# A change to a kernel

A Trainium2 kernel in raw Bass for eight cores. Each change is traced through the code before it is run; then its result is given, and at the end why.

## The inputs

From the reference program:

~~~python
kernel_name = 'mk_sandwich_d1_jaxref_2048_7a04d7'
def setup_inputs(seed: int = 0):
    np.random.seed(seed)
    _w = jnp.asarray
    def _L0_attn_setup():
        import jax, jax.numpy as jnp
        import numpy as np
        import math
        D_MODEL = 2048
        NUM_HEADS = 16
        D_K = D_MODEL // NUM_HEADS
        SEQ_LEN = 2048
        THETA = 10000.0
        BATCH = 2
        def _rope(t):
            S = t.shape[-2]
            dk = t.shape[-1]
            inv_freq = jnp.exp(-math.log(THETA) * jnp.arange(0, dk, 2, dtype=jnp.float32) / dk)
            pos = jnp.arange(S, dtype=jnp.float32)
            freqs = pos[:, None] * inv_freq[None, :]
            cos = jnp.cos(freqs)
            sin = jnp.sin(freqs)
            t1 = t[..., ::2]
            t2 = t[..., 1::2]
            rot = jnp.stack([t1 * cos - t2 * sin, t1 * sin + t2 * cos], axis=-1)
            return rot.reshape(t.shape)
        key = jax.random.key(seed)
        ks = jax.random.split(key, 5)
        std = (2.0 / (D_MODEL + D_MODEL)) ** 0.5
        return {'x': jax.random.normal(ks[0], (BATCH, SEQ_LEN, D_MODEL), dtype=jnp.float32), 'Wq': jax.random.normal(ks[1], (D_MODEL, D_MODEL), dtype=jnp.float32) * std, 'Wk': jax.random.normal(ks[2], (D_MODEL, D_MODEL), dtype=jnp.float32) * std, 'Wv': jax.random.normal(ks[3], (D_MODEL, D_MODEL), dtype=jnp.float32) * std, 'Wo': jax.random.normal(ks[4], (D_MODEL, D_MODEL), dtype=jnp.float32) * std}
    _L0_attn_in = _L0_attn_setup()
    def _L0_ffn_setup():
        import jax, jax.numpy as jnp
        import numpy as np
        HIDDEN = 2048
        INTER = 5632
        B, S = (2, 2048)
        def _ternary(key, shape):
            return jax.random.randint(key, shape, -1, 2).astype(jnp.float32)
        key = jax.random.key(seed)
        ks = jax.random.split(key, 7)
        x = jax.random.normal(ks[0], (B, S, HIDDEN), dtype=jnp.float32)
        gate_w = _ternary(ks[1], (INTER, HIDDEN))
        up_w = _ternary(ks[2], (INTER, HIDDEN))
        down_w = _ternary(ks[3], (HIDDEN, INTER))
        gate_s = jax.random.uniform(ks[4], (INTER,), minval=0.01, maxval=0.1, dtype=jnp.float32)
        up_s = jax.random.uniform(ks[5], (INTER,), minval=0.01, maxval=0.1, dtype=jnp.float32)
        down_s = jax.random.uniform(ks[6], (HIDDEN,), minval=0.01, maxval=0.1, dtype=jnp.float32)
        return {'x': x, 'gate_w': gate_w, 'up_w': up_w, 'down_w': down_w, 'gate_s': gate_s, 'up_s': up_s, 'down_s': down_s}
    _L0_ffn_in = _L0_ffn_setup()
    _d = {
        "L0_attn_x": _L0_attn_in["x"],
        "L0_attn_Wq": _L0_attn_in["Wq"],
        "L0_attn_Wk": _L0_attn_in["Wk"],
        "L0_attn_Wv": _L0_attn_in["Wv"],
        "L0_attn_Wo": _L0_attn_in["Wo"],
        "L0_ffn_gate_w": _L0_ffn_in["gate_w"],
        "L0_ffn_up_w": _L0_ffn_in["up_w"],
        "L0_ffn_down_w": _L0_ffn_in["down_w"],
        "L0_ffn_gate_s": _L0_ffn_in["gate_s"],
        "L0_ffn_up_s": _L0_ffn_in["up_s"],
        "L0_ffn_down_s": _L0_ffn_in["down_s"],
    }
    _x0 = _d["L0_attn_x"]
    _d["L0_attn_x"] = jax.random.normal(jax.random.fold_in(jax.random.key(seed), 1), (2, 4096, 2048), dtype=_x0.dtype)
    del _x0
    return _d
~~~

## The kernel

This version passes the check below. Parts that the changes do not touch are left out, as marked.

~~~python
import math
from contextlib import ExitStack
import numpy as np
import ml_dtypes
import concourse.bass as bass
import concourse.mybir as mybir
from concourse.bass_utils import run_bass_kernel_spmd
F32 = mybir.dt.float32
BF16 = mybir.dt.bfloat16
AF = mybir.ActivationFunctionType
ALU = mybir.AluOpType
B, S, D, H, DK, I = 2, 4096, 2048, 16, 128, 5632
DC = D // 128
# ... lines 14 to 20 stand in the diff
KIB = 1024
def bcast_ap(t, nrep, ncols):
    return bass.AP(t, 0, [[ncols, 128], [0, nrep], [1, ncols]])
class Chain:
    def __init__(self, engine, sem):
        self.engine = engine
        self.sem = sem
        self.n = 0
    def step(self, instruction):
        instruction.then_inc(self.sem, 1)
        self.n += 1
        self.engine.wait_ge(self.sem, self.n)
def build_nc():
# ... lines 34 to 41 left out
    wd_h = nc.dram_tensor("wd", [4, NG, 128, 4, 512], F32, kind="ExternalInput").ap()
    gs_h = nc.dram_tensor("gs", [128, IB], F32, kind="ExternalInput").ap()
    us_h = nc.dram_tensor("us", [128, IB], F32, kind="ExternalInput").ap()
    ds_h = nc.dram_tensor("ds", [D], F32, kind="ExternalInput")
# ... lines 46 to 63 stand in the diff
        ident = e(nc.sbuf_tensor("ident_s", [128, 128], BF16))
# ... lines 65 to 71 stand in the diff
        wk_sb = at("wk_sb", [128, H, DC, 128], BF16, 0)
        xs = [at(f"xs{i}", [128, D], F32, 64 + 8 * i) for i in range(8)]
# ... lines 74 to 111 stand in the diff
        psC = e(nc.psum_tensor("psC", [128, 512], F32))
        psD = e(nc.psum_tensor("psD", [128, 512], F32))
        psE = e(nc.psum_tensor("psE", [128, 1024], F32))
# ... lines 115 to 120 stand in the diff
        xs_ld = [sem(f"xs_ld{i}") for i in range(8)]
        xt_ld = [sem(f"xt_ld{i}") for i in range(2)]
        vx_st = sem("vx_st")
# ... lines 124 to 126 left out
        x_tr = sem("x_tr")
        ln_cp = sem("ln_cp")
        lnq_st = sem("lnq_st")
        wk_ld = [sem(f"wk_ld{h}") for h in range(H)]
# ... lines 131 to 133 left out
        k_read = sem("k_read")
        k_rope = sem("k_rope")
        k_st = [sem(f"k_st{i}") for i in range(4)]
        v_mm = sem("v_mm")
        v_cp = sem("v_cp")
        v_st = [sem(f"v_st{i}") for i in range(4)]
        wq_ld = [sem(f"wq_ld{h}") for h in range(H)]
        lnq_ld = [sem(f"lnq_ld{i}") for i in range(2)]
        q_mm = sem("q_mm")
        q_read = sem("q_read")
        q_rope = sem("q_rope")
        mask_ld = sem("mask_ld")
        ksb_ld = [sem(f"ksb_ld{i}") for i in range(2)]
        vsb_ld = [sem(f"vsb_ld{i}") for i in range(2)]
        sc_mm = sem("sc_mm")
# ... lines 149 to 159 stand in the diff
        o_stat = sem("o_stat")
        o_var = sem("o_var")
# ... lines 162 to 176 left out
        dw_ld = [sem(f"dw_ld{g}") for g in range(NG)]
# ... lines 178 to 182 left out
        d_root = sem("d_root")
        d_scale = sem("d_scale")
# ... lines 185 to 193 stand in the diff
        STEPS += [("K", 0, 0), ("S", 0, 6), ("N", 0, 5), ("T", 0, 4),
                  ("K", 0, 1), ("S", 0, 7), ("N", 0, 6), ("T", 0, 5),
                  ("K", 0, 2), ("N", 0, 7), ("T", 0, 6), ("K", 0, 3), ("T", 0, 7)]
        STEPS += [("R", 0, h) for h in range(4)]
# ... lines 198 to 209 left out
        for s in range(2, 7):
            n_pairs = 12 if s == 2 else 16
            for i in range(n_pairs):
                STEPS += [("V", s, i + 16 - n_pairs), ("K", s, i), ("R", s, i)]
                if i < 12:
# ... lines 215 to 223 stand in the diff
        with nc.Block() as block:
            @block.sync
            def _(sp):
# ... lines 227 to 229 left out
                sp.dma_start(out=ident[:], in_=ident_h).then_inc(scales_ld, 16)
                sp.dma_start(out=mask_sb[:], in_=mask_h).then_inc(mask_ld, 16)
                for i in range(1, 8):
                    sp.dma_start(out=xs[i][:], in_=xk_h[i]).then_inc(xs_ld[i], 16)
                for i in range(2):
                    sp.dma_start(out=tab[i][:], in_=rope_h[i]).then_inc(tab_ld[i], 16)
                ku = vu = 0
                for kind, s, i in STEPS:
# ... lines 238 to 240 left out
                    if kind == "T" and i % 4 == 3:
                        sp.wait_ge(ln_cp, 2 * i + 2)
                        sp.dma_start(out=lnq_scr[i // 4], in_=qst[i // 4 == 1][:]).then_inc(lnq_st, 16)
                    if kind == "R":
                        sp.wait_ge(k_rope, ku + 1)
                        sp.dma_start(out=k_scr[i, :, s * 512:(s + 1) * 512], in_=kout[ku % 4][:]
                                     ).then_inc(k_st[ku % 4], 16)
# ... lines 248 to 253 stand in the diff
                            sp.wait_ge(lnq_st, 16 * 2)
                            for j in range(2):
                                sp.dma_start(out=xt[j][:], in_=xk_h[8 + j]).then_inc(xt_ld[j], 16)
# ... lines 257 to 264 stand in the diff
                            sp.wait_ge(x_norm, 32)
                            for nt in range(2):
                                sp.dma_start(out=lnq[nt][:], in_=lnq_scr[4 * nt:4 * nt + 4].rearrange(
# ... lines 268 to 286 stand in the diff
                for t in range(8):
                    sp.wait_ge(x2_sum, 4 * t + 4)
# ... lines 289 to 292 left out
                sp.wait_ge(hdn_done, 2 * IB)
                sp.dma_start(out=x2s[0][:], in_=x2_scr[0]).then_inc(x2s_ld[0], 16)
                sp.dma_start(out=x2s[1][:], in_=x2_scr[1]).then_inc(x2s_ld[1], 16)
                for t in range(8):
                    sp.wait_ge(fin, t + 1)
                    sp.dma_start(out=out_h[t], in_=x2s[t % 2][:]).then_inc(out_st[t % 2], 16)
                    if t + 2 < 8:
                        sp.wait_ge(out_st[t % 2], 16 * (t // 2 + 1))
                        sp.dma_start(out=x2s[t % 2][:], in_=x2_scr[t + 2]).then_inc(x2s_ld[t % 2], 16)
                sp.wait_ge(out_st[0], 16 * 4)
# ... lines 303 to 324 stand in the diff
                        pool.wait_ge(u_mm, done + 1)
                    pool.dma_start(out=gsb[ib % 3][:], in_=wg_h[ib]).then_inc(gu_ld[ib % 3], 16)
                    pool.dma_start(out=usb[ib % 3][:], in_=wu_h[ib]).then_inc(gu_ld[ib % 3], 16)
# ... lines 328 to 332 left out
                pool.wait_ge(hdn_done, 2 * IB)
                for g in range(8, NG):
                    pool.dma_start(out=dsb[g][:], in_=wd_h[0, g]).then_inc(dw_ld[g], 16)
                for c in range(1, 4):
                    for g in range(NG):
                        pool.wait_ge(d_group, 8 * (NG * (c - 1) + g + 1))
# ... lines 339 to 345 stand in the diff
                    if kind == "T":
                        pair = 4 if i < 8 and i % 2 == 1 else 6
                        before = i - 2 if i <= 8 else i - 1
                        pe.wait_ge(x_norm, i + 1)
                        for half in range(2):
                            if before >= 0:
                                pe.wait_ge(ln_cp, 2 * before + half + 1)
# ... lines 353 to 357 left out
                            tr.then_inc(x_tr, 1)
                    if kind == "K":
                        if s == 0:
                            pe.wait_ge(wk_ld[i], 16)
                        if i == 0:
                            pe.wait_ge(ln_cp, 8 * (s + 1))
                        if ku >= 4:
                            pe.wait_ge(k_read, ku - 3)
                        for dc in range(DC):
                            mm = pe.matmul(bank[ku % 4], wk_sb[:, i, dc, :], lnT[s % 2][:, dc, :],
                                           start=dc == 0, stop=dc == DC - 1)
                        mm.then_inc(k_mm, 1)
                        ku += 1
                    if kind == "V":
# ... lines 372 to 374 left out
                        pe.wait_ge(ln_cp, max(2 * (4 * s + j + 1), 16))
                        if vu >= 2:
                            pe.wait_ge(v_cp, vu - 1)
                        for dc in range(DC):
                            mm = pe.matmul(bank[4 + vu % 2], lnT[s % 2][:, dc, 128 * j:128 * (j + 1)],
# ... lines 380 to 458 stand in the diff
                        b16 = bank[O_BANK[t % 2][2 + half]].bitcast(BF16)
                        for i in range(8):
                            f = 8 * half + i
                            tr = pe.transpose(b16[:, 128 * i:128 * (i + 1)], h2k[:, 128 * f:128 * (f + 1)],
                                              ident[:])
                        tr.then_inc(h2_tr, 1)
# ... lines 465 to 477 stand in the diff
                            pe.wait_ge(o_norm, 4 * (t - 1))
                        if t >= 2 and i >= 2:
                            pe.wait_ge(h2_cp, 2 * (t - 2) + i - 1)
                        for h in range(H):
                            mm = pe.matmul(bank[O_BANK[t % 2][i]], ctxT[t // 4][:, h, 128 * (t % 4):128 * (t % 4 + 1)],
                                           wos[c][:, h, :], start=h == 0, stop=h == H - 1)
                        mm.then_inc(o_mm, 1)
                    if t >= 1:
                        transposes(t - 1)
                for n, (ib, nt) in enumerate(UNITS):
                    if n == 2:
                        transposes(7)
                    if n < 4 or nt == 0:
                        pe.wait_ge(gu_ld[ib % 3], 32 * (ib // 3 + 1))
# ... lines 492 to 502 left out
                    for dc in range(DC):
                        mm = pe.matmul(bank[gb], gsb[ib % 3][:, dc, :], h2T[:, dc, nt * 512:(nt + 1) * 512],
                                       start=dc == 0, stop=dc == DC - 1)
                    mm.then_inc(g_mm, 1)
                    if n >= 4:
                        pe.wait_ge(hdn_done, n - 3)
                    for dc in range(DC):
                        mm = pe.matmul(bank[ub], usb[ib % 3][:, dc, :], h2T[:, dc, nt * 512:(nt + 1) * 512],
                                       start=dc == 0, stop=dc == DC - 1)
                    mm.then_inc(u_mm, 1)
# ... lines 513 to 519 stand in the diff
                for c in range(3):
                    for g in range(NG):
                        pe.wait_ge(dw_ld[g], 16 * (c + 1))
                        for t in range(8):
                            if c == 0 and g == 0 and t == 0:
                                pe.wait_ge(hdn_done, 2 * IB)
# ... lines 526 to 528 left out
                for t in range(8):
                    pe.wait_ge(d_ev, 8 * 2 + t + 1)
                    for g in range(NG):
                        if t == 0:
                            pe.wait_ge(dw_ld[g], 16 * 4)
# ... lines 534 to 540 stand in the diff
                    if kind == "S":
# ... lines 542 to 544 left out
                    if kind == "T":
                        pair = 4 if i < 8 and i % 2 == 1 else 6
                        s, j = divmod(i, 4)
                        if j == 0 and s >= 2:
                            act.wait_ge(lnq_st, 16 * s)
                        for half in range(2):
                            act.wait_ge(x_tr, 2 * i + half + 1)
                            rows = bank[pair + half].bitcast(BF16).rearrange("p (f c) -> p f c", f=8)
                            fs = slice(8 * half, 8 * half + 8)
                            act.copy(qst[s == 1][:, fs, 32 * j:32 * (j + 1)], rows[:, :, 0:32])
# ... lines 555 to 588 stand in the diff
                    act.wait_ge(o_scale, t + 1)
                    if t >= 1:
                        act.wait_ge(x2_st, 16 * t)
                    for i, c in enumerate((2, 3, 0, 1)):
                        act.activation(x2t[:, 512 * c:512 * (c + 1)], bank[O_BANK[t % 2][i]], AF.Identity,
                                       scale=rs[0][:, 0:1], bias=rs[0][:, 1:2]).then_inc(o_norm, 1)
                    act.wait_ge(x2_var, t + 1)
                    act.activation(rs[1][:, 0:1], mv[1][:, 1:2], AF.Sqrt, bias=epsb[:]).then_inc(x2_root, 1)
                    for half in range(2):
                        act.wait_ge(h2_tr, 2 * t + half + 1)
# ... lines 599 to 616 left out
            def _(dve):
                own = Chain(dve, v_own)
                dve.wait_ge(scales_ld, 48)
                def rotate(ps, table, out, read, done, n):
                    dve.tensor_tensor(t1[:], ps, table[:, 0, :], ALU.mult)
                    dve.tensor_tensor(t2[0:64, :], ps[64:128, :], table[0:64, 1, :], ALU.mult)
                    dve.tensor_tensor(t2[64:128, :], ps[0:64, :], table[64:128, 1, :], ALU.mult
                                      ).then_inc(read, 1)
                    dve.wait_ge(read, n + 1)
                    dve.tensor_add(out, t1[:], t2[:]).then_inc(done, 1)
                    dve.wait_ge(done, n + 1)
                ku = 0
                for kind, s, i in STEPS:
# ... lines 630 to 639 left out
                    if kind == "N":
                        dve.wait_ge(x_root, i + 1)
                        own.step(dve.reciprocal(rs[i % 2][:, 0:1], rs[i % 2][:, 0:1]))
                        if i >= 2:
                            dve.wait_ge(x_tr, 2 * i - (2 if i < 8 else 0))
                        dve.tensor_scalar(xbf[i % 2 if i < 8 else 0][:], x[:], mv[i % 2][:, 0:1], rs[i % 2][:, 0:1],
                                          ALU.subtract, ALU.mult).then_inc(x_norm, 1)
                    if kind == "R":
# ... lines 648 to 650 left out
                        if ku >= 4:
# ... lines 652 to 701 stand in the diff
                    return dve.scalar_tensor_tensor(rs[k][:, 1:2], mv[k][:, 0:1], -1.0, rs[k][:, 0:1],
                                                    ALU.mult, ALU.mult).then_inc(done, 1)
                for t in range(8):
# ... lines 705 to 721 left out
                    own.step(dve.reciprocal(rs[1][:, 0:1], rs[1][:, 0:1]))
                    if t >= 1:
                        dve.wait_ge(h2_tr, 2 * t)
# ... lines 725 to 735 stand in the diff
                for c in range(3):
                    for t in range(8):
                        dve.wait_ge(d_group, 8 * (NG * c + NG - 1) + t + 1)
# ... lines 739 to 743 left out
                for t in range(8):
                    dve.wait_ge(d_group, 8 * NG * 3 + NG * (t + 1))
                    vc = vd[:, t, 1536:2048]
                    dve.tensor_tensor(vc, bank[t], ds_bc[:, 1536:2048], ALU.mult).then_inc(d_ev, 1)
# ... lines 748 to 753 left out
                    dve.tensor_tensor(x2s[t % 2][:], x2s[t % 2][:], yd[:], ALU.add).then_inc(fin, 1)
    return nc
def _host_prep(inputs):
# ... lines 757 to 783 left out
    ident = np.eye(128, dtype=ml_dtypes.bfloat16)
# ... lines 785 to 791 left out
    for core in range(8):
        b, c = core // 4, core % 4
        qpos = (128 * np.arange(32)[:, None] + 32 * c + np.arange(32)[None, :]).reshape(-1)
        qpos_all.append((b, qpos))
        own = 32 * c + np.arange(32)
# ... lines 797 to 803 stand in the diff
            "wg": wg_t, "wu": wu_t, "wd": wd_t,
            "gs": gs_t, "us": us_t, "ds": ds, "ident": ident,
            "xn": np.ascontiguousarray(x[b][qpos].reshape(8, 128, D)),
# ... lines 807 to 815 left out
    for core in range(8):
# ... lines 817 to 820 left out
~~~

## The check

Each version is built for the chip and then run in the instruction-level simulator with its race detector on. The run must end, and the outputs must be finite and agree with the reference within bounds. A version can fail by a data race, a semaphore race, a deadlock, NaN or inf, wrong values, a read of memory that it has not written, or a refusal by the build. The simulator fills memory that was never written with NaN and refuses most reads of bytes that still belong to an earlier tile.

## Change 1, to the kernel above

~~~diff
--- before.py
+++ after.py
@@ -14,7 +14,7 @@
 IB = I // 128
 NG = IB // 4
 NQ = 1024
-NVX = 12
+NVX = 11
 NT = NQ // 512
 SCALE = 1.0 / math.sqrt(DK)
 EPS = 1e-5
@@ -46,18 +46,18 @@
     xn_h = nc.dram_tensor("xn", [8, 128, D], F32, kind="ExternalInput").ap()
     ident_h = nc.dram_tensor("ident", [128, 128], BF16, kind="ExternalInput").ap()
     rope_h = nc.dram_tensor("rope", [10, 128, 2, 512], F32, kind="ExternalInput").ap()
-    mask_h = nc.dram_tensor("mask", [128, 32], BF16, kind="ExternalInput").ap()
+    mask_h = nc.dram_tensor("mask", [128, 512], BF16, kind="ExternalInput").ap()
     out_h = nc.dram_tensor("out", [8, 128, D], F32, kind="ExternalOutput").ap()
     lnq_scr = nc.dram_tensor("lnq_scr", [8, 128, DC, 128], BF16).ap()
     k_scr = nc.dram_tensor("k_scr", [H, 128, S], BF16).ap()
-    v_scr = nc.dram_tensor("v_scr", [H // 2, 128, S // 128, 256], BF16).ap()
+    v_scr = nc.dram_tensor("v_scr", [H // 2, 128, S // 128, 258], BF16).ap()
     x2_scr = nc.dram_tensor("x2_scr", [8, 128, D], F32).ap()
     es = ExitStack()
     with es:
         e = es.enter_context
         def sem(name):
             return e(nc.semaphore(name))
-        ones_c = e(nc.sbuf_tensor("ones_c", [128, 128], BF16))
+        rc = e(nc.sbuf_tensor("rc", [128, 4], F32))
         epsb = e(nc.sbuf_tensor("epsb", [128, 1], F32))
         gs_sb = e(nc.sbuf_tensor("gs_sb", [128, IB], F32))
         us_sb = e(nc.sbuf_tensor("us_sb", [128, IB], F32))
@@ -65,7 +65,7 @@
         bst = [e(nc.sbuf_tensor(f"bst{i}", [128, 4, 6], F32)) for i in range(8)]
         mv = [e(nc.sbuf_tensor(f"mv{i}", [128, 2], F32)) for i in range(2)]
         rs = [e(nc.sbuf_tensor(f"rs{i}", [128, 2], F32)) for i in range(2)]
-        mask_sb = e(nc.sbuf_tensor("mask_sb", [128, 32], BF16))
+        mask_sb = e(nc.sbuf_tensor("mask_sb", [128, 512], BF16))
         area = 19 * KIB
         def at(name, shape, dtype, kib):
             return nc.alloc_sbuf_tensor_at(name, shape, dtype, offset=int(area + kib * KIB))
@@ -74,38 +74,38 @@
         wv_sb = at("wv_sb", [128, 4, DC, 512], BF16, 64)
         lnT = [at(f"lnT{i}", [128, DC, 512], BF16, 128 + 16 * i) for i in range(2)]
         xt = [at(f"xt{i}", [128, D], F32, 160 + 8 * i) for i in range(2)]
-        vx = [at(f"vx{i}", [128, 2, 256], BF16, 160 + i) for i in range(12)]
+        vx = [at(f"vx{i}", [128, 2, 258], BF16, 160 + i * 33 / 32) for i in range(NVX)]
         xbf = [at(f"xbf{i}", [128, D], BF16, 188 if i == 1 else 176) for i in range(2)]
         qst = [at(f"qst{i}", [128, DC, 128], BF16, 172 if i == 1 else 180) for i in range(2)]
         kout = [at(f"kout{i}", [128, 512], BF16, 184 + i) for i in range(4)]
-        vout = [at(f"vout{i}", [128, 2, 256], BF16, 188 + i) for i in range(4)]
-        tab = [at(f"tab{i}", [128, 2, 512], F32, 192 + 4 * i) for i in range(2)]
-        t1 = at("t1", [128, 512], F32, 200)
-        t2 = at("t2", [128, 512], F32, 202)
+        vout = [at(f"vout{i}", [128, 2, 258], BF16, 188 + i * 33 / 32) for i in range(4)]
+        tab = [at(f"tab{i}", [128, 2, 512], F32, 192.25 + 4 * i) for i in range(2)]
+        t1 = at("t1", [128, 512], F32, 200.25)
+        t2 = at("t2", [128, 512], F32, 202.25)
         wq_sb = at("wq_sb", [128, H, DC, 128], BF16, 0)
         lnq = [at(f"lnq{i}", [128, 4, DC, 128], BF16, 160 if i == 0 else 128) for i in range(2)]
-        qT = at("qT", [128, H, NQ], BF16, 64)
-        ctxT = [at(f"ctxT{i}", [128, H, 512], BF16, 128 if i == 0 else 176) for i in range(2)]
-        vsb = [at(f"vsb{i}", [128, S // 128, 256], BF16, 96 + 16 * i) for i in range(2)]
-        ksb = [at(f"ksb{i}", [128, S], BF16, 144 + 8 * i) for i in range(2)]
-        esb = [at(f"esb{i}", [128, 1024], BF16, 160 + 2 * i) for i in range(4)]
-        cs = at("cs", [128, 512], F32, 168)
-        dn = at("dn", [128, 512], F32, 170)
-        rr = at("rr", [128, 512], F32, 172)
+        ctxT = [at(f"ctxT{i}", [128, H, 512], BF16, 144 if i == 0 else 176) for i in range(2)]
+        vsb = [at(f"vsb{i}", [128, S // 128, 2, 129], BF16, 64 + 16.25 * i) for i in range(2)]
+        ksb = [at(f"ksb{i}", [128, S], BF16, 97 + 8 * i) for i in range(2)]
+        qT = [at(f"qT{i}", [128, NQ], BF16, 113 + 2 * i) for i in range(3)]
+        esb = [at(f"esb{i}", [128, 1024], BF16, 119 + 2 * i) for i in range(4)]
+        ctxk = [at(f"ctxk{i}", [128, 128], BF16, 127 + i / 4) for i in range(4)]
         wos = [at(f"wos{c}", [128, DC, 512], BF16, 16 * c) for c in range(4)]
         h2T = at("h2T", [128, DC, NQ], BF16, 64)
         xn = [at(f"xn{i}", [128, D], F32, 96 + 8 * i) for i in range(2)]
         x2t = at("x2t", [128, D], F32, 112)
         h2k = at("h2k", [128, D], BF16, 120)
         ds_bc = at("ds_bc", [128, D], F32, 192)
-        hdn = [at(f"hdn{i}", [128, IB // 2, NQ], BF16, 96 * i) for i in range(2)]
-        gsb = [at(f"gsb{i}", [128, DC, 128], BF16, 144 + 8 * i) for i in range(3)]
-        usb = [at(f"usb{i}", [128, DC, 128], BF16, 148 + 8 * i) for i in range(3)]
+        hdn_kib = [0, 8, 16, 24, 32, 40, 48, 56, 96, 104, 112]
+        hdn = [at(f"hdn{g}", [128, 4, NQ], BF16, hdn_kib[g]) for g in range(NG)]
+        gu_kib = [128, 136, 160]
+        gsb = [at(f"gsb{i}", [128, DC, 128], BF16, gu_kib[i]) for i in range(3)]
+        usb = [at(f"usb{i}", [128, DC, 128], BF16, gu_kib[i] + 4) for i in range(3)]
         gt = [at(f"gt{i}", [128, 512], BF16, 168 + i) for i in range(4)]
-        dw_kib = [44, 48, 52, 56, 60, 176, 180, 184, 188, 200, 140]
+        dw_kib = [120, 124, 144, 148, 152, 156, 172, 176, 180, 184, 188]
         dsb = [at(f"dsb{g}", [128, 4, 512], BF16, dw_kib[g]) for g in range(NG)]
         vd = at("vd", [128, 8, D], BF16, 64)
-        x2s = [at(f"x2s{i}", [128, D], F32, 144 + 8 * i) for i in range(2)]
+        x2s = [at(f"x2s{i}", [128, D], F32, 128 + 8 * i) for i in range(2)]
         yd = at("yd", [128, D], F32, 160)
         psA = e(nc.psum_tensor("psA", [128, 1024], F32))
         psB = e(nc.psum_tensor("psB", [128, 1024], F32))
@@ -115,6 +115,8 @@
         bank = [psA[:, 0:512], psA[:, 512:1024], psB[:, 0:512], psB[:, 512:1024],
                 psC[:], psD[:], psE[:, 0:512], psE[:, 512:1024]]
         ones_set = sem("ones_set")
+        vx_ones = sem("vx_ones")
+        vout_ones = sem("vout_ones")
         scales_ld = sem("scales_ld")
         v_own = sem("v_own")
         g_own = sem("g_own")
@@ -149,11 +151,9 @@
         exp_done = sem("exp_done")
         mask_done = sem("mask_done")
         av_mm = sem("av_mm")
-        den_cp = sem("den_cp")
+        ctx_tok = sem("ctx_tok")
+        c_tr = sem("c_tr")
         ctx_cp = sem("ctx_cp")
-        recip = sem("recip")
-        ctx0_done = sem("ctx0_done")
-        ctx1_done = sem("ctx1_done")
         wo_ld = [sem(f"wo_ld{c}") for c in range(4)]
         xn_ld = [sem(f"xn_ld{i}") for i in range(2)]
         o_mm = sem("o_mm")
@@ -185,9 +185,12 @@
         d_norm = sem("d_norm")
         fin = sem("fin")
         out_st = [sem(f"out_st{i}") for i in range(2)]
-        GROUPS = ([(kt, 1, 1024 - 32 * kt) for kt in range(16)]
-                  + [(kt, 2, 1024 - 32 * kt) for kt in range(16, 24, 2)] + [(24, 4, 256), (28, 4, 128)])
-        NGR = len(GROUPS)
+        PAIRS = [(t, kt) for t in range(8) for kt in range(4 * t + 4)]
+        NGR = len(PAIRS) // 8
+        ENDS = {(2 * (t + 1) * (t + 2) - 1) // 8: t for t in range(8)}
+        Q_PART = {0: (0, 0, 3), 1: (0, 3, 6), 2: (0, 6, 8), 3: (0, 8, 10), 4: (0, 10, 12), 5: (0, 12, 14),
+                  6: (0, 14, 16), 10: (1, 0, 4), 11: (1, 4, 8), 12: (1, 8, 12), 13: (1, 12, 16)}
+        Q_BANK = [7, 6, 4, 5]
         STEPS = [("S", 0, 0), ("S", 0, 1), ("N", 0, 0)]
         for t in range(2, 6):
             STEPS += [("S", 0, t), ("N", 0, t - 1), ("T", 0, t - 2)]
@@ -215,9 +218,9 @@
                     STEPS += [("SNT"[i % 3], s + 1, 4 * (s + 1) + i // 3)]
             for i in range(n_pairs, 16):
                 STEPS += [("K", s, i), ("R", s, i)]
+        STEPS += [("V", 7, i) for i in range(16)]
         for h in range(H):
             STEPS += [("K", 7, h), ("R", 7, h)]
-        STEPS += [("V", 7, i) for i in range(16)]
         O_BANK = [[2, 3, 0, 1], [6, 7, 4, 5]]
         UNITS = [(0, 0), (1, 0), (0, 1), (1, 1)] + [(ib, nt) for ib in range(2, IB) for nt in range(NT)]
         U_BANK = [(2, 3), (0, 1), (6, 7), (4, 5)]
@@ -248,6 +251,15 @@
                         ku += 1
                         if i == H - 1:
                             sp.dma_start(out=tab[s % 2][:], in_=rope_h[s + 2]).then_inc(tab_ld[s % 2], 16)
+                        if s == 7 and i == 3:
+                            sp.wait_ge(v_mm, 128)
+                            for j in range(4):
+                                sp.wait_ge(v_st[j], 16 * ((127 - NVX - j) // 4 + 1))
+                            sp.dma_start(out=vsb[0][:], in_=v_scr[0].rearrange("p k (a c) -> p k a c", a=2)
+                                         ).then_inc(vsb_ld[0], 16)
+                            for j in range(2):
+                                sp.wait_ge(k_st[j], 16 * 29)
+                                sp.dma_start(out=ksb[j][:], in_=k_scr[j]).then_inc(ksb_ld[j], 16)
                     if kind == "V":
                         if vu == 16:
                             sp.wait_ge(vx_st, 16 * NVX)
@@ -257,8 +269,8 @@
                         j, q = divmod(i, 4)
                         sp.wait_ge(v_cp, vu + 1)
                         sp.dma_start(out=v_scr[2 * q:2 * q + 2, :, 4 * s + j, :].rearrange("a p c -> p a c"),
-                                     in_=(vx[vu] if vu < NVX else vout[vu % 4])[:]
-                                     ).then_inc(vx_st if vu < NVX else v_st[vu % 4], 16)
+                                     in_=(vx[vu] if vu < NVX else vout[(vu - NVX) % 4])[:]
+                                     ).then_inc(vx_st if vu < NVX else v_st[(vu - NVX) % 4], 16)
                         vu += 1
                         if s == 7 and i == 0:
                             sp.wait_ge(lnq_st, 16 * 8)
@@ -268,19 +280,17 @@
                                     "s p d c -> p s d c")).then_inc(lnq_ld[nt], 16)
                 for i in range(4):
                     sp.wait_ge(k_st[i], 16 * 32)
-                    sp.wait_ge(v_st[i], 16 * (128 - NVX) // 4)
-                sp.wait_ge(v_mm, 128)
-                for h in range(H):
+                for h in range(2, H):
                     if h % 2 == 0:
                         if h >= 4:
                             sp.wait_ge(av_mm, NGR * (h - 2))
-                        sp.dma_start(out=vsb[(h // 2) % 2][:], in_=v_scr[h // 2]
+                        sp.dma_start(out=vsb[(h // 2) % 2][:],
+                                     in_=v_scr[h // 2].rearrange("p k (a c) -> p k a c", a=2)
                                      ).then_inc(vsb_ld[(h // 2) % 2], 16)
-                    if h >= 2:
-                        sp.wait_ge(av_mm, NGR * (h - 1))
+                    sp.wait_ge(av_mm, NGR * (h - 1))
                     sp.dma_start(out=ksb[h % 2][:], in_=k_scr[h]).then_inc(ksb_ld[h % 2], 16)
                 sp.wait_ge(av_mm, NGR * H)
-                sp.wait_ge(ctx1_done, H)
+                sp.wait_ge(c_tr, 8 * H)
                 sp.dma_start(out=ds_bc[:], in_=bass.AP(ds_h, 0, [[0, 128], [1, D]])).then_inc(ds_ld, 16)
                 sp.dma_start(out=xn[0][:], in_=xn_h[0]).then_inc(xn_ld[0], 16)
                 sp.dma_start(out=xn[1][:], in_=xn_h[1]).then_inc(xn_ld[1], 16)
@@ -303,22 +313,24 @@
                 sp.wait_ge(out_st[1], 16 * 4)
             @block.gpsimd
             def _(pool):
-                pool.memset(ones_c[:], 1.0).then_inc(ones_set, 1)
                 pool.memset(epsb[:], EPS).then_inc(ones_set, 1)
+                for i in range(NVX):
+                    pool.memset(bass.AP(vx[i], 128, [[516, 128], [129, 4], [1, 1]]), 1.0).then_inc(vx_ones, 1)
                 pool.wait_ge(xs_ld[2], 16)
                 for q in range(4):
                     for h in range(4 * q, 4 * q + 4):
                         pool.dma_start(out=wk_sb[:, h, :, :], in_=wk_h[h]).then_inc(wk_ld[h], 16)
                     pool.wait_ge(x_norm, 2 * q + 2)
                     pool.dma_start(out=wv_sb[:, q, :, :], in_=wv_h[q]).then_inc(wv_ld[q], 16)
+                pool.wait_ge(x_tr, 16)
+                for i in range(4):
+                    pool.memset(bass.AP(vout[i], 128, [[516, 128], [129, 4], [1, 1]]), 1.0).then_inc(vout_ones, 1)
                 for h in range(H):
                     pool.wait_ge(k_mm, 7 * H + h + 1)
                     pool.dma_start(out=wq_sb[:, h, :, :], in_=wq_h[h]).then_inc(wq_ld[h], 16)
-                pool.wait_ge(q_mm, 2 * H)
                 for c in range(4):
-                    pool.wait_ge(av_mm, NGR * (2 * c + 1))
+                    pool.wait_ge(q_mm, 2 * (4 * c + 4))
                     pool.dma_start(out=wos[c][:], in_=wo_h[c]).then_inc(wo_ld[c], 16)
-                pool.wait_ge(av_mm, NGR * H)
                 for ib in range(IB):
                     if ib >= 3:
                         done = max(n for n, u in enumerate(UNITS) if u[0] == ib - 3)
@@ -339,7 +351,7 @@
                         pool.dma_start(out=dsb[g][:], in_=wd_h[c, g]).then_inc(dw_ld[g], 16)
             @block.tensor
             def _(pe):
-                pe.wait_ge(ones_set, 2)
+                pe.wait_ge(mask_ld, 16)
                 pe.wait_ge(scales_ld, 48)
                 ku = vu = 0
                 for kind, s, i in STEPS:
@@ -380,79 +392,74 @@
                                            wv_sb[:, q, dc, :], start=dc == 0, stop=dc == DC - 1)
                         mm.then_inc(v_mm, 1)
                         vu += 1
-                for u in range(2 * H):
+                def queries(u, first, last):
                     h, nt = divmod(u, 2)
-                    if h == 0:
-                        pe.wait_ge(lnq_ld[nt], 16)
-                    if nt == 0:
+                    if first == 0:
+                        if h == 0:
+                            pe.wait_ge(lnq_ld[nt], 16)
                         pe.wait_ge(wq_ld[h], 16)
-                    if u < 4:
-                        pe.wait_ge(k_read, 128)
-                    else:
-                        pe.wait_ge(q_read, u - 3)
-                    for dc in range(DC):
-                        mm = pe.matmul(bank[u % 4], wq_sb[:, h, dc, :], lnq[nt][:, :, dc, :],
+                        if u >= 4:
+                            pe.wait_ge(q_read, u)
+                    for dc in range(first, last):
+                        mm = pe.matmul(bank[Q_BANK[u] if u < 4 else 7], wq_sb[:, h, dc, :], lnq[nt][:, :, dc, :],
                                        start=dc == 0, stop=dc == DC - 1)
-                    mm.then_inc(q_mm, 1)
-                pe.wait_ge(v_cp, 128)
-                slot = [psA, psB]
+                    if last == DC:
+                        mm.then_inc(q_mm, 1)
+                def accumulator(n):
+                    c = 256 * (n // 2 % 2)
+                    return bank[4 + n % 2][:, c:c + 129]
                 def scores(b):
                     h, g = divmod(b, NGR)
-                    kt, tiles, n = GROUPS[g]
                     if g == 0:
                         pe.wait_ge(ksb_ld[h % 2], 16 * (h // 2 + 1))
                         pe.wait_ge(q_rope, 2 * (h + 1))
                     if b >= 2:
                         pe.wait_ge(exp_done, b - 1)
-                    else:
-                        pe.wait_ge(q_read, 2 * H - 2 + 2 * b)
-                    for i in range(max(tiles, 2)):
-                        if tiles == 1:
-                            k, q, w, at_ = kt, 32 * kt + i * (n // 2), n // 2, 512 * i
-                        else:
-                            k, q, w, at_ = kt + i, 32 * kt, n, (512 if tiles == 2 else n) * i
-                        mm = pe.matmul(slot[b % 2][:, at_:at_ + w], ksb[h % 2][:, 128 * k:128 * (k + 1)],
-                                       qT[:, h, q:q + w], start=True, stop=True)
+                    for i in range(8):
+                        t, kt = PAIRS[8 * g + i]
+                        mm = pe.matmul((psA, psB)[b % 2][:, 128 * i:128 * (i + 1)],
+                                       ksb[h % 2][:, 128 * kt:128 * (kt + 1)],
+                                       qT[h % 3][:, 128 * t:128 * (t + 1)], start=True, stop=True)
                     mm.then_inc(sc_mm, 1)
                 def values(b):
                     h, g = divmod(b, NGR)
-                    kt, tiles, n = GROUPS[g]
-                    eb = esb[b % 4]
-                    def half(hf, k, col, q, w):
-                        v = bass.AP(vsb[(h // 2) % 2], k * 256 + (h % 2) * 128,
-                                    [[(S // 128) * 256, 128], [1, 128]])
-                        last = 15 if hf == 0 else 31
-                        pe.matmul((psC if hf == 0 else psD)[:, q:q + w], v, eb[:, col:col + w],
-                                  start=k == 0, stop=k == last)
-                        return pe.matmul(bank[6 + hf][:, q:q + w], ones_c[:], eb[:, col:col + w],
-                                         start=k == 0, stop=k == last)
                     if g == 0:
                         pe.wait_ge(vsb_ld[(h // 2) % 2], 16 * (h // 4 + 1))
-                        pe.wait_ge(mask_done, b + 1)
-                        if h >= 1:
-                            pe.wait_ge(ctx0_done, h)
-                        half(0, 0, 0, 0, 512)
-                        if h >= 1:
-                            pe.wait_ge(den_cp, h)
-                            pe.wait_ge(ctx_cp, h)
-                        mm = half(1, 0, 512, 0, 512)
-                    elif tiles == 1:
-                        pe.wait_ge(exp_done, b + 1)
-                        w0 = 512 - 32 * kt
-                        half(1, kt, w0, 0, 512)
-                        pe.wait_ge(mask_done, b + 1)
-                        mm = half(0, kt, 0, 32 * kt, w0)
-                    else:
-                        pe.wait_ge(mask_done, b + 1)
-                        for i in range(tiles):
-                            mm = half(1, kt + i, (n + 32) * i, 32 * (kt + i) - 512, n - 32 * i)
+                    pe.wait_ge(exp_done, b + 1)
+                    for i in range(8):
+                        t, kt = PAIRS[8 * g + i]
+                        if kt == 0 and 8 * h + t >= 4:
+                            pe.wait_ge(ctx_tok, 8 * h + t - 3)
+                        if kt == 4 * t:
+                            pe.wait_ge(mask_done, 8 * h + t + 1)
+                        mm = pe.matmul(accumulator(t), esb[b % 4][:, 128 * i:128 * (i + 1)],
+                                       vsb[(h // 2) % 2][:, kt, h % 2, :], start=kt == 0, stop=kt == 4 * t + 3)
                     mm.then_inc(av_mm, 1)
+                def turn(h, t):
+                    n = 8 * h + t
+                    pe.wait_ge(ctx_tok, n + 1)
+                    if t % 4 == 0 and h >= 1:
+                        pe.wait_ge(ctx_cp, 2 * (h - 1) + t // 4 + 1)
+                    pe.transpose(bank[6].bitcast(BF16)[:, 128 * t:128 * (t + 1)], ctxk[n % 4][:], ident[:]
+                                 ).then_inc(c_tr, 1)
+                pe.wait_ge(ln_cp, 64)
+                pe.wait_ge(v_cp, 128)
+                for u in range(4):
+                    queries(u, 0, DC)
+                pe.wait_ge(k_read, 128)
                 scores(0)
                 scores(1)
+                pe.wait_ge(q_read, 4)
                 for b in range(NGR * H):
+                    h, g = divmod(b, NGR)
                     if b + 2 < NGR * H:
                         scores(b + 2)
+                    if h + 2 < H and g in Q_PART:
+                        nt, first, last = Q_PART[g]
+                        queries(2 * (h + 2) + nt, first, last)
                     values(b)
+                    if b >= 3 and (b - 3) % NGR in ENDS:
+                        turn((b - 3) // NGR, ENDS[(b - 3) % NGR])
                 def transposes(t):
                     pe.wait_ge(h2_tok, t + 1)
                     for half in range(2):
@@ -465,13 +472,12 @@
                 for t in range(8):
                     for i, c in enumerate((2, 3, 0, 1)):
                         if t == 0 and i == 0:
-                            pe.wait_ge(ctx0_done, H)
+                            pe.wait_ge(ctx_cp, 2 * H - 1)
                             pe.wait_ge(exp_done, NGR * H)
+                        if t == 0 and i == 1:
+                            turn(H - 1, 7)
                         if t == 1 and i == 0:
-                            pe.wait_ge(den_cp, H)
-                            pe.wait_ge(ctx_cp, H)
-                        if t == 4 and i == 0:
-                            pe.wait_ge(ctx1_done, H)
+                            pe.wait_ge(ctx_cp, 2 * H)
                         if t == 0:
                             pe.wait_ge(wo_ld[c], 16)
                         if t >= 2 and i == 0:
@@ -513,7 +519,7 @@
                 def down(c, g, t):
                     for j in range(4):
                         ib = 4 * g + j
-                        mm = pe.matmul(bank[t], hdn[ib // 22][:, ib % 22, 128 * t:128 * (t + 1)],
+                        mm = pe.matmul(bank[t], hdn[g][:, j, 128 * t:128 * (t + 1)],
                                        dsb[g][:, j, :], start=ib == 0, stop=ib == IB - 1)
                     mm.then_inc(d_group, 1)
                 pe.wait_ge(silu, 2 * IB)
@@ -534,7 +540,8 @@
                         down(3, g, t)
             @block.scalar
             def _(act):
-                act.wait_ge(ones_set, 2)
+                act.wait_ge(ones_set, 1)
+                act.wait_ge(vx_ones, NVX)
                 act.wait_ge(scales_ld, 48)
                 vu = 0
                 for kind, s, i in STEPS:
@@ -555,34 +562,19 @@
                             act.copy(lnT[s % 2][:, fs, 128 * j:128 * (j + 1)], rows).then_inc(ln_cp, 1)
                     if kind == "V":
                         act.wait_ge(v_mm, vu + 1)
+                        if vu == NVX:
+                            act.wait_ge(vout_ones, 4)
                         if vu >= NVX + 4:
-                            act.wait_ge(v_st[vu % 4], 16 * ((vu - NVX) // 4))
-                        vo = vx[vu] if vu < NVX else vout[vu % 4]
-                        act.copy(vo[:].rearrange("p a c -> p (a c)"), bank[4 + vu % 2]).then_inc(v_cp, 1)
+                            act.wait_ge(v_st[(vu - NVX) % 4], 16 * ((vu - NVX) // 4))
+                        vo = vx[vu] if vu < NVX else vout[(vu - NVX) % 4]
+                        act.copy(bass.AP(vo, 0, [[516, 128], [129, 4], [1, 128]]),
+                                 bank[4 + vu % 2].rearrange("p (a c) -> p a c", a=4)).then_inc(v_cp, 1)
                         vu += 1
-                slot = [psA, psB]
-                def copy_ctx(h):
-                    act.wait_ge(av_mm, NGR * (h + 1))
-                    if h >= 1:
-                        act.wait_ge(ctx1_done, h)
-                    act.copy(cs[:], psD[:]).then_inc(ctx_cp, 1)
                 for b in range(NGR * H):
-                    h, g = divmod(b, NGR)
-                    kt, tiles, n = GROUPS[g]
-                    if g == 1 and h >= 1:
-                        copy_ctx(h - 1)
                     act.wait_ge(sc_mm, b + 1)
                     if b >= 4:
                         act.wait_ge(av_mm, b - 3)
-                    if tiles == 4:
-                        act.activation(esb[b % 4][:, 0:4 * n], slot[b % 2][:, 0:4 * n], AF.Exp, scale=SCALE
-                                       ).then_inc(exp_done, 1)
-                    else:
-                        w = n // 2 if tiles == 1 else n
-                        act.activation(esb[b % 4][:, 0:2 * w].rearrange("p (a c) -> p a c", a=2),
-                                       bass.AP(slot[b % 2], 0, [[1024, 128], [512, 2], [1, w]]),
-                                       AF.Exp, scale=SCALE).then_inc(exp_done, 1)
-                copy_ctx(H - 1)
+                    act.activation(esb[b % 4][:], (psA, psB)[b % 2][:], AF.Exp, scale=SCALE).then_inc(exp_done, 1)
                 for t in range(8):
                     act.wait_ge(o_var, t + 1)
                     act.activation(rs[0][:, 0:1], mv[0][:, 1:2], AF.Sqrt, bias=epsb[:]).then_inc(o_root, 1)
@@ -652,50 +644,51 @@
                             dve.wait_ge(k_st[ku % 4], 16 * (ku // 4))
                         rotate(bank[ku % 4], tab[s % 2], kout[ku % 4][:], k_read, k_rope, ku)
                         ku += 1
+                def rotate_queries(u):
+                    h, nt = divmod(u, 2)
+                    dve.wait_ge(q_mm, u + 1)
+                    rotate(bank[Q_BANK[u] if u < 4 else 7], tab[nt], qT[h % 3][:, 512 * nt:512 * (nt + 1)],
+                           q_read, q_rope, u)
+                def finish(h, t):
+                    n = 8 * h + t
+                    acc, c = bank[4 + t % 2], 256 * (t // 2 % 2)
+                    dve.wait_ge(av_mm, NGR * h + (2 * (t + 1) * (t + 2) - 1) // 8 + 1)
+                    own.step(dve.reciprocal(rc[:, n % 4:n % 4 + 1], acc[:, c + 128:c + 129]))
+                    if n >= 4:
+                        dve.wait_ge(c_tr, n - 3)
+                    dve.tensor_scalar(ctxk[n % 4][:], acc[:, c:c + 128], rc[:, n % 4:n % 4 + 1], None, ALU.mult
+                                      ).then_inc(ctx_tok, 1)
+                def copy_half(h, half):
+                    dve.wait_ge(c_tr, 8 * h + 4 * half + 4)
+                    dve.tensor_copy(ctxT[half][:, h, :], bank[6].bitcast(BF16)[:, 512 * half:512 * (half + 1)]
+                                    ).then_inc(ctx_cp, 1)
                 for i in range(2):
                     dve.wait_ge(tab_ld[i], 16 * 5)
-                for u in range(2 * H):
-                    h, nt = divmod(u, 2)
-                    dve.wait_ge(q_mm, u + 1)
-                    rotate(bank[u % 4], tab[nt], qT[:, h, 512 * nt:512 * (nt + 1)], q_read, q_rope, u)
+                for u in range(4):
+                    rotate_queries(u)
                 dve.wait_ge(mask_ld, 16)
-                def reciprocals(n, src):
-                    q = slice(128 * n, 128 * (n + 1))
-                    dve.reciprocal(rr[:, q], src[:, q]).then_inc(recip, 1)
-                def copy_den(h):
-                    dve.wait_ge(av_mm, NGR * (h + 1))
-                    dve.tensor_copy(dn[:], bank[7]).then_inc(den_cp, 1)
-                    dve.wait_ge(den_cp, h + 1)
-                def second_half(h):
-                    dve.wait_ge(recip, 8 * h + 8)
-                    dve.wait_ge(ctx_cp, h + 1)
-                    dve.tensor_mul(ctxT[1][:, h, :], cs[:], rr[:]).then_inc(ctx1_done, 1)
-                    dve.wait_ge(ctx1_done, h + 1)
                 for b in range(NGR * H):
                     h, g = divmod(b, NGR)
-                    kt, tiles, n = GROUPS[g]
-                    if g == 0 and h >= 1:
-                        copy_den(h - 1)
-                    dve.wait_ge(exp_done, b + 1)
-                    ed = bass.AP(esb[b % 4], 0, [[1024, 128], [n + 32, tiles], [1, 32]])
-                    dve.tensor_mul(ed, ed, bass.AP(mask_sb, 0, [[32, 128], [0, tiles], [1, 32]])
-                                   ).then_inc(mask_done, 1)
-                    if h >= 1 and 1 <= g <= 4:
-                        reciprocals(g - 1, dn)
-                    if h >= 1 and g == 5:
-                        second_half(h - 1)
-                    if 17 <= g <= 20:
-                        if g == 17:
-                            dve.wait_ge(av_mm, NGR * h + 16)
-                        reciprocals(g - 17, bank[6])
-                    if g == 21:
-                        dve.wait_ge(recip, 8 * h + 4)
-                        dve.tensor_mul(ctxT[0][:, h, :], psC[:], rr[:]).then_inc(ctx0_done, 1)
-                        dve.wait_ge(ctx0_done, h + 1)
-                copy_den(H - 1)
-                for n in range(4):
-                    reciprocals(n, dn)
-                second_half(H - 1)
+                    if g in ENDS:
+                        p = 128 * (2 * (ENDS[g] + 1) * (ENDS[g] + 2) - 4 - 8 * g)
+                        dve.wait_ge(exp_done, b + 1)
+                        ed = esb[b % 4][:, p:p + 512]
+                        dve.tensor_mul(ed, ed, mask_sb[:]).then_inc(mask_done, 1)
+                    if b >= 1 and (b - 1) % NGR in ENDS:
+                        finish((b - 1) // NGR, ENDS[(b - 1) % NGR])
+                    if g == 3 and h >= 1:
+                        if h == 1:
+                            for i in range(4):
+                                dve.wait_ge(k_st[i], 16 * 32)
+                                dve.wait_ge(v_st[i], 16 * ((127 - NVX - i) // 4 + 1))
+                            dve.wait_ge(lnq_st, 16 * 8)
+                        copy_half(h - 1, 1)
+                    if g == 8:
+                        copy_half(h, 0)
+                    if h + 2 < H and g in (7, 13):
+                        rotate_queries(2 * (h + 2) + (g == 13))
+                finish(H - 1, 7)
+                copy_half(H - 1, 1)
                 def scale_rows(k, roots, n, done):
                     dve.wait_ge(roots, n)
                     own.step(dve.reciprocal(rs[k][:, 0:1], rs[k][:, 0:1]))
@@ -725,11 +718,11 @@
                     dve.tensor_scalar(h2k[:], x2t[:], mv[1][:, 0:1], rs[1][:, 0:1], ALU.subtract, ALU.mult
                                       ).then_inc(h2_tok, 1)
                 for n, (ib, nt) in enumerate(UNITS):
-                    if (ib, nt) == (IB // 2, 0):
+                    if (ib, nt) == (32, 0):
                         dve.wait_ge(x2_st, 16 * 8)
                     dve.wait_ge(silu, n + 1)
                     dve.wait_ge(u_mm, n + 1)
-                    dve.scalar_tensor_tensor(hdn[ib // 22][:, ib % 22, nt * 512:(nt + 1) * 512],
+                    dve.scalar_tensor_tensor(hdn[ib // 4][:, ib % 4, nt * 512:(nt + 1) * 512],
                                              bank[U_BANK[n % 4][1]], us_sb[:, ib:ib + 1], gt[n % 4][:],
                                              ALU.mult, ALU.mult).then_inc(hdn_done, 1)
                 dve.wait_ge(ds_ld, 16)
@@ -797,7 +790,9 @@
         in_tile = np.concatenate([own, np.setdiff1d(np.arange(128), own)])
         kpos = (128 * np.arange(32)[:, None] + in_tile[None, :]).reshape(-1)
         rope = np.stack([rope_t(p) for p in list(kpos.reshape(8, 512)) + list(qpos.reshape(2, 512))])
-        mask = (in_tile[:, None] <= own[None, :]).astype(ml_dtypes.bfloat16)
+        tiles = 128 * np.arange(4)
+        mask = ((tiles[None, :, None] + in_tile[:, None, None] <= (tiles[:, None] + own[None, :]).reshape(-1))
+                .reshape(128, 512).astype(ml_dtypes.bfloat16))
         in_maps.append({
             "xk": np.ascontiguousarray(x[b][kpos].reshape(32, 128, D)),
             "wq": wq_t, "wk": wk_t, "wv": wv_t, "wo": wo_t,
~~~

### Trace

1. The diff, hunk by hunk.
   - `NVX` goes from 12 to 11, and `mask` becomes [128, 512].
   - `v_scr` rows become 258 wide. `ones_c` goes and `rc` comes.
   - SBUF is remapped: `vx`, `vout`, `tab`, `vsb` with a 129th column, `ksb`, three `qT`, `esb`, `ctxk`, `ctxT`, `hdn`, `gsb`/`usb`, `dsb`, `x2s`.
   - Semaphores: `vx_ones`, `vout_ones`, `ctx_tok`, `c_tr` replace the den, recip and ctx0/ctx1 ones.
   - `PAIRS`, `ENDS`, `Q_PART`, `Q_BANK` are new. V(7) moves ahead of K(7).
   - SP loads `vsb[0]` and `ksb` early. Pool writes ones and drops its `av_mm` waits.
   - PE gets `queries`, `values`, `turn`; ACT gets one wide exp; DVE gets `finish` and `copy_half`.
   - The host builds a new mask.

2. Do the new addresses collide?
   - `vx` and `vout` take 2·258·2 = 1032 bytes at a pitch of 1056. `vout` ends at 192.125, under `tab` at 192.25, and `t2` ends at 204.25.
   - Attention: `vsb` ends at 80.125 and 96.375, `ksb` takes 97–113, `qT` 113–119, `esb` 119–127, `ctxk` 127–128. All lie in `wv_sb`, last read by V(7), and SP waits `v_mm, 128`.
   - The area end grows by 0.25 KiB to 19 + 204.25 = 223.25 KiB, under 224 KiB. In the 19 KiB block the mask adds 960 bytes and `ones_c` gives back 256. That block is not totalled here.

3. Are the ones written before use, and not over live data?
   - ACT waits `vx_ones, NVX` before any copy, and `vout_ones, 4` at `vu == NVX`.
   - `vout` overlaps `xbf[1]` (188). Pool waits `x_tr, 16`, so all transposes of tiles 0–7 are complete, and later tiles use `xbf[0]`. The overlap is closed.

4. Semaphore counts for the V stores.
   - 117 stores go through `vout`. Slot 0 gets 30 and slots 1–3 get 29; `(116 - j)//4 + 1` gives 30, 29, 29, 29.
   - ACT at vu = 15 waits `v_st[0]` ≥ 16 and at vu = 127 waits `v_st[0]` ≥ 16·29. Both are the earlier uses of that slot.
   - The early `ksb` load waits `k_st[j], 16*29`; the 29th store on slots 0 and 1 is ku = 112 and 113, the last for heads 0 and 1. No increment for ku = 116 has been issued yet, so no ambiguous wait.

5. Does moving V(7) hurt `lnq`? `lnq[1]` lies on `lnT[0]`, read by K(6) and V(6). SP loads it after `v_cp` 113, hence after PE ran V(7,0), which follows every K(6). `lnq[0]` waits `x_norm, 32`. This is safe.

6. Group arithmetic.
   - 144 pairs give `NGR` = 18. `ENDS` is {0:0, 1:1, 2:2, 4:3, 7:4, 10:5, 13:6, 17:7}.
   - The mask offset p is 0, 0, 512, 512, 0, 0, 512, 512 elements, so the four diagonal tiles always lie in one `esb`.
   - The host mask broadcasts (128,4,1) against 128 query positions, matching tiles 4t to 4t+3.
   - The 129th column sums the weights. Key order and `kpos` agree.

7. Is there a deadlock? PE issues `scores(b+2)` and the query parts before `values(b)`. DVE at g = 7 needs query part g = 6; at g = 13 it needs part 13, issued before `values(13)`. `finish(h,0)` at g = 1 needs `c_tr` 8h−3, `turn(h-1,4)`, issued at g = 10 of the previous head. `copy_half(h-1,1)` at g = 3 needs `turn(h-1,7)`, issued at g = 2. No cycle appears.

8. Does the accumulation itself hold? Accumulators t and t+2 share a bank: `bank[4 + n % 2]`, columns 0 or 256. `start=kt == 0` clears the bits of the whole bank. Each group ends at kt = 4t+3 before the next begins, so no open group loses its bits, and the finished data stays.

9. But who reads that bank meanwhile? Take h = 0.
   - t = 0 finishes in group 0 in bank 4. Group 1 holds pairs 8–11 (t = 1) and 12–15 (t = 2, bank 4, column 256).
   - The t = 2 start waits only `if kt == 0 and 8 * h + t >= 4`, which is false for n = 2. For later heads it waits `ctx_tok, 8h + t - 3`, the finish of four tiles earlier, not two.
   - `values(1)` also waits `mask_done` 2. DVE at b = 1 issues the `mask_done` multiply first and `finish(0, 0)` after it. So that token does not cover the reciprocal and `tensor_scalar` that read `acc` in bank 4.
   - Nothing orders DVE reading bank 4 columns 0–128 against PE writing columns 256–384 of bank 4, all partitions.
   - The bytes are disjoint, but the Trainium skill's PSUM page says a TensorE write and a VectorE read of one bank and quadrant collide even at different addresses, and that protection must be by bank × quadrant.

10. Does it recur? t = 3 starts in group 3 on bank 5. `finish(1)` is issued at DVE b = 2 after mask t = 2, and `values(3)` takes no later token, so it is unordered as well. Bank 6: `turn(h,0)` waits `copy_half(h-1,0)` only, while `copy_half(h-1,1)` at DVE g = 3 reads the other half of bank 6. That pair is unordered too. `turn(h,4)`, by contrast, follows `mask_done` of t = 5, issued after `copy_half(h,0)`.

11. Remaining places.
   - `ctxT[1]` waits `k_st`, `v_st` and `lnq_st`. `wos[c]` waits `q_mm` for its four heads.
   - `gsb` sits on `lnq`, all read once `q_mm` is 32.
   - `hdn` groups 8–10 lie on `xn` and `x2t`, and (32, 0) waits `x2_st`.
   - The first eight `dsb` loads have left-out waits, so nothing is concluded there.
   - Bank 7 is guarded by `q_read`.

12. Weighing. Addresses, counts, mask and order of heads hold. The open point is same-bank PSUM access with no ordering, first at bank 4 between `finish(0, 0)` and the t = 2 matmuls, in a window where both are ready at about the same time. If the detector compared only byte ranges this would pass, since the bytes differ. By the bank rule the forecast is a PSUM bank conflict.

Verdict before the run: it fails with a data race (chance of passing: 42 in 100).

### Result

The version failed with a data race.

~~~text
PsumBankConflict: PSUM bank conflict (core 0): DVE READ(psC) and the earlier PE WRITE(psC) both use PSUM bank 4, partitions 0-31, and nothing orders them: the earlier instruction is PE instruction #4726 and engine DVE is only synchronized with PE instructions through #4707.
Prior Instruction I-6424 :  PE Matmult out=[dt.float32@psC_set+256:[[512, 128], [1, 129]]] in=[dt.bfloat16@vsb0_89_set+774:[[8256, 128], [1, 129]], dt.bfloat16@esb1_97_set+896:[[1024, 128], [1, 128]]] start_tensor_calc=False stop_tensor_calc=False tile_size=(128, 128) tile_position=(0, 0)  update:S[av_mm]++1
Current Instruction I-21174 : DVE Reciprocal out=[dt.float32@rc_set:[[4, 128], [1, 1]]] in=[dt.float32@psC_set+128:[[512, 128], [1, 1]]]  update:S[v_own]++1
~~~

## Trying a fix

Step 9 found it: PE #4726 is pair 15, (2, 3), at `psC` column 256, `esb1` +896; the reciprocal at column 128 is `finish(0, 0)`, synchronized only through #4707. The token wait must be two tiles back. Step 10's bank 6 slip needs the immediately preceding `ctx_cp`.

~~~diff
--- before.py
+++ after.py
@@ -429,6 +429,6 @@
                     for i in range(8):
                         t, kt = PAIRS[8 * g + i]
-                        if kt == 0 and 8 * h + t >= 4:
-                            pe.wait_ge(ctx_tok, 8 * h + t - 3)
+                        if kt == 0 and 8 * h + t >= 2:
+                            pe.wait_ge(ctx_tok, 8 * h + t - 1)
                         if kt == 4 * t:
                             pe.wait_ge(mask_done, 8 * h + t + 1)
@@ -439,6 +439,6 @@
                     n = 8 * h + t
                     pe.wait_ge(ctx_tok, n + 1)
-                    if t % 4 == 0 and h >= 1:
-                        pe.wait_ge(ctx_cp, 2 * (h - 1) + t // 4 + 1)
+                    if t % 4 == 0 and h + t >= 1:
+                        pe.wait_ge(ctx_cp, 2 * h + t // 4)
                     pe.transpose(bank[6].bitcast(BF16)[:, 128 * t:128 * (t + 1)], ctxk[n % 4][:], ident[:]
                                  ).then_inc(c_tr, 1)
~~~

Tile n now waits for `finish` of n - 2, always ended in an earlier group. `turn(h, 0)` waits for `copy_half(h - 1, 1)`, whose transpose comes at g = 2; `turn(h, 4)` waits for `copy_half(h, 0)`, fed at g = 7. The added waits close no cycle, and no address or total changes. The remaining risk is a hidden fault, such as the first eight `dsb` loads behind left-out waits. That weighs less than the ordering now supplied. Chance of passing: 85 in 100.

The patched version passed the check.

The pass confirms that the bank conflict is gone and that the check found nothing behind it, though the patched version was not run on a chip. The patch cures the fault by ordering each bank's readers and writer. It gives up the overlap of a tile's matmuls with `finish` two tiles back. At `turn(h, 4)` it only repeats an order that `mask_done` already gave, and no run tested the bank 6 hunk alone.

## Why change 1 failed

The deciding rule is on the Trainium skill's PSUM page: accesses by two engines to one bank and 32-partition quadrant need an order, even at disjoint columns. Before the change each accumulator had a bank of its own, and the next head's first matmuls waited for `ctx0_done` (`psC` and bank 6) or for `den_cp` and `ctx_cp` (bank 7 and `psD`).

On a chip the page says such overlap raises `PSUM_COLLISION` and mostly gives the reader wrong data, so harm is possible there (not run).

The trace in hindsight. The forecast was right. Step 9 decided it: the missing wait at t = 2, the mask multiply issued ahead of `finish(0, 0)`, and the bank-by-quadrant rule.

The result settles the doubt in step 12 whether only byte ranges are compared: disjoint columns are reported.

Step 10's other pairs were not reached by the failing run. By the code both are real: bank 5 (t = 3 against `finish(0, 1)`) and bank 6, where `turn(h, 0)` waits `ctx_cp` 2h−1 but the other half's copy is 2h. The patched version has neither: the new `ctx_tok` wait covers the first and `pe.wait_ge(ctx_cp, 2 * h + t // 4)` the second.

Step 10 missed one more pair. From the second head on, t = 1 starts in group 0 on bank 5, while DVE issues `finish(h - 1, 7)`, which reads that bank, after the mask multiply of t = 0. The old `ctx_tok` wait there reached only to the finish of tile 8h - 3. The new one asks for 8h tokens and so covers `finish(h - 1, 7)`.

Step 11 rested partly on left-out lines, and said so.

To carry over. When two accumulators are packed into disjoint columns of one PSUM bank, check that each matmul into that bank is ordered, by its own wait or by an earlier one, against the other engine's accesses to any column there in the same quadrants. A token counted per column slot can come too late.
